# Limiting the number of outstanding feature gathers on the GpSimd queue in the edge stage

A Trainium2 kernel in raw Bass, reviewed for correctness before it was run.

## The reference

~~~python
import numpy as np
import jax
import jax.numpy as jnp
def _softmax(x, axis=-1):
    return jax.nn.softmax(x, axis=axis)
def _gelu(x):
    return jax.nn.gelu(x, approximate=True)
def _silu(x):
    return jax.nn.silu(x)
def _sigmoid(x):
    return jax.nn.sigmoid(x)
def _layernorm(x, axis=-1, eps=1e-05):
    m = jnp.mean(x, axis=axis, keepdims=True)
    v = jnp.var(x, axis=axis, keepdims=True)
    return (x - m) / jnp.sqrt(v + eps)
def _scatter_add(tgt, idx, src, axis=0):
    return tgt.at[idx].add(src)
def _segment_sum(src, seg, n):
    return jax.ops.segment_sum(src, seg, n)
kernel_name = 'mk_gnn_ffn_d1_gnn_r8_e10ea5'
def setup_inputs(seed: int=0):
    np.random.seed(seed)
    _w = jnp.asarray
    def _rec_inputs():
        import jax
        import jax.numpy as jnp
        _gk = jax.random.key(seed)
        x = -0.0001126 + 1 * jax.random.normal(jax.random.fold_in(_gk, 1), (3750, 256), jnp.float32)
        src = jax.random.randint(jax.random.fold_in(_gk, 2), (120000,), 0, 3750, jnp.int32)
        dst = jnp.minimum((3750 * jax.random.uniform(jax.random.fold_in(_gk, 3), (120000,)) ** 2.0).astype(jnp.int32), 29999)
        _o = jnp.argsort(dst, stable=True)
        src = src[_o]
        dst = dst[_o]
        edge_type_8 = jax.random.randint(jax.random.fold_in(_gk, 12), (120000,), 0, 8, jnp.int32)
        return (x, src, dst, edge_type_8)
    x, src, dst, edge_type_8 = _rec_inputs()
    def _L0_gnn_setup():
        import jax, jax.numpy as jnp
        import numpy as np
        N_NODES = 3750
        N_EDGES = 60000
        IN_FEAT = 256
        OUT_FEAT = 256
        N_RELS = 8
        N_HEADS = 4
        HEAD_DIM = OUT_FEAT // N_HEADS
        LEAKY_SLOPE = 0.2
        key = jax.random.key(seed)
        ks = jax.random.split(key, 8)
        inputs = jax.random.normal(ks[0], (N_NODES, IN_FEAT), dtype=jnp.float32)
        conv_weights = jax.random.normal(ks[1], (N_RELS, N_HEADS, IN_FEAT, HEAD_DIM), dtype=jnp.float32) * (1.0 / np.sqrt(IN_FEAT))
        attn_l = jax.random.normal(ks[2], (N_RELS, N_HEADS, HEAD_DIM), dtype=jnp.float32) * 0.1
        attn_r = jax.random.normal(ks[3], (N_RELS, N_HEADS, HEAD_DIM), dtype=jnp.float32) * 0.1
        h_bias = jax.random.normal(ks[4], (OUT_FEAT,), dtype=jnp.float32) * 0.02
        edge_src = jax.random.randint(ks[5], (N_EDGES,), 0, N_NODES, dtype=jnp.int32)
        edge_dst = jax.random.randint(ks[6], (N_EDGES,), 0, N_NODES, dtype=jnp.int32)
        edge_type = jax.random.randint(ks[7], (N_EDGES,), 0, N_RELS, dtype=jnp.int32)
        return {'inputs': inputs, 'conv_weights': conv_weights, 'attn_l': attn_l, 'attn_r': attn_r, 'h_bias': h_bias, 'edge_src': edge_src, 'edge_dst': edge_dst, 'edge_type': edge_type}
    _L0_gnn_all = _L0_gnn_setup()
    _L0_gnn_in = {k: v for k, v in _L0_gnn_all.items() if k in ('conv_weights', 'attn_l', 'attn_r', 'h_bias')}
    del _L0_gnn_all
    def _L0_ffn_setup():
        import jax, jax.numpy as jnp
        import numpy as np
        TOP_K = 2
        LN_EPS = 1e-05
        key = jax.random.key(seed)
        ks = jax.random.split(key, 8)
        B, S, D, E, H = (16, 1024, 256, 8, 1024)
        x = jax.random.normal(ks[0], (B, S, D), dtype=jnp.float32)
        Wr = jax.random.normal(ks[1], (D, E), dtype=jnp.float32) * 0.1
        br = jnp.zeros((E,), dtype=jnp.float32)
        ln_g = jnp.ones((E, D), dtype=jnp.float32)
        ln_b = jnp.zeros((E, D), dtype=jnp.float32)
        W1 = jax.random.normal(ks[2], (E, D, H), dtype=jnp.float32) * (1.0 / np.sqrt(D))
        b1 = jnp.zeros((E, H), dtype=jnp.float32)
        W2 = jax.random.normal(ks[3], (E, H, D), dtype=jnp.float32) * (1.0 / np.sqrt(H))
        b2 = jnp.zeros((E, D), dtype=jnp.float32)
        return {'x': x, 'Wr': Wr, 'br': br, 'ln_g': ln_g, 'ln_b': ln_b, 'W1': W1, 'b1': b1, 'W2': W2, 'b2': b2}
    _L0_ffn_all = _L0_ffn_setup()
    _L0_ffn_in = {k: v for k, v in _L0_ffn_all.items() if k in ('Wr', 'br', 'ln_g', 'ln_b', 'W1', 'b1', 'W2', 'b2')}
    del _L0_ffn_all
    return {'x': x, 'src': src, 'dst': dst, 'edge_type_8': edge_type_8, 'L0_gnn_conv_weights': _L0_gnn_in['conv_weights'], 'L0_gnn_attn_l': _L0_gnn_in['attn_l'], 'L0_gnn_attn_r': _L0_gnn_in['attn_r'], 'L0_gnn_h_bias': _L0_gnn_in['h_bias'], 'L0_ffn_Wr': _L0_ffn_in['Wr'], 'L0_ffn_br': _L0_ffn_in['br'], 'L0_ffn_ln_g': _L0_ffn_in['ln_g'], 'L0_ffn_ln_b': _L0_ffn_in['ln_b'], 'L0_ffn_W1': _L0_ffn_in['W1'], 'L0_ffn_b1': _L0_ffn_in['b1'], 'L0_ffn_W2': _L0_ffn_in['W2'], 'L0_ffn_b2': _L0_ffn_in['b2']}
def reference(x, src, dst, edge_type_8, L0_gnn_conv_weights, L0_gnn_attn_l, L0_gnn_attn_r, L0_gnn_h_bias, L0_ffn_Wr, L0_ffn_br, L0_ffn_ln_g, L0_ffn_ln_b, L0_ffn_W1, L0_ffn_b1, L0_ffn_W2, L0_ffn_b2):
    import jax
    import jax.numpy as jnp
    def _L0_gnn_ref(inputs, conv_weights, attn_l, attn_r, h_bias, edge_src, edge_dst, edge_type):
        import jax, jax.numpy as jnp
        import numpy as np
        N_NODES = 3750
        N_EDGES = 60000
        IN_FEAT = 256
        OUT_FEAT = 256
        N_RELS = 8
        N_HEADS = 4
        HEAD_DIM = OUT_FEAT // N_HEADS
        LEAKY_SLOPE = 0.2
        feat_all = jnp.einsum('ni,rhid->rnhd', inputs, conv_weights)
        feat_src_e = feat_all[edge_type, edge_src]
        feat_dst_e = feat_all[edge_type, edge_dst]
        el = jnp.sum(feat_src_e * attn_l[edge_type], axis=-1)
        er = jnp.sum(feat_dst_e * attn_r[edge_type], axis=-1)
        e = jax.nn.leaky_relu(el + er, negative_slope=LEAKY_SLOPE)
        m = jax.ops.segment_max(e, edge_dst, num_segments=N_NODES)
        ex = jnp.exp(e - m[edge_dst])
        denom = jax.ops.segment_sum(ex, edge_dst, num_segments=N_NODES)
        alpha = ex / denom[edge_dst]
        h = jax.ops.segment_sum(alpha[..., None] * feat_src_e, edge_dst, num_segments=N_NODES)
        h = h.reshape(N_NODES, OUT_FEAT) + h_bias
        return h
    def _L0_ffn_ref(x, Wr, br, ln_g, ln_b, W1, b1, W2, b2):
        import jax, jax.numpy as jnp
        import numpy as np
        TOP_K = 2
        LN_EPS = 1e-05
        B, S, D = x.shape
        N = B * S
        xt = x.reshape(N, D)
        logits = xt @ Wr + br
        probs = jax.nn.softmax(logits, axis=-1)
        top_p, top_idx = jax.lax.top_k(probs, TOP_K)
        weights = top_p / top_p.sum(axis=-1, keepdims=True)
        mu = xt.mean(axis=-1, keepdims=True)
        var = ((xt - mu) ** 2).mean(axis=-1, keepdims=True)
        xn = (xt - mu) * jax.lax.rsqrt(var + LN_EPS)
        xe = xn[None, :, :] * ln_g[:, None, :] + ln_b[:, None, :]
        h = jax.nn.gelu(jnp.einsum('end,edh->enh', xe, W1) + b1[:, None, :], approximate=False)
        y = jnp.einsum('enh,ehd->end', h, W2) + b2[:, None, :]
        y_tok = jnp.transpose(y, (1, 0, 2))
        sel = jnp.take_along_axis(y_tok, top_idx[:, :, None], axis=1)
        out = (weights[:, :, None] * sel).sum(axis=1)
        return out.reshape(B, S, D)
    x = x + _L0_gnn_ref(_layernorm(x, axis=-1), L0_gnn_conv_weights, L0_gnn_attn_l, L0_gnn_attn_r, L0_gnn_h_bias, src, dst, edge_type_8)
    x = x + _L0_ffn_ref(_layernorm(x, axis=-1)[None], L0_ffn_Wr, L0_ffn_br, L0_ffn_ln_g, L0_ffn_ln_b, L0_ffn_W1, L0_ffn_b1, L0_ffn_W2, L0_ffn_b2)[0]
    return x
_drawn_inputs = setup_inputs
def setup_inputs(seed=0):
    import zlib
    import numpy as np
    out = dict(_drawn_inputs(seed))
    spreads = {'L0_ffn_br': (0.0, 0.1),
     'L0_ffn_ln_g': (1.0, 0.2),
     'L0_ffn_ln_b': (0.0, 0.1),
     'L0_ffn_b1': (0.0, 0.1),
     'L0_ffn_b2': (0.0, 0.1)}
    factors = {}
    for name, (base, spread) in spreads.items():
        noise = np.random.default_rng([zlib.crc32(name.encode()), seed]).standard_normal(out[name].shape)
        drawn = base * np.exp(spread * noise) if base else spread * noise
        out[name] = jnp.asarray(drawn.astype(out[name].dtype))
    for name, factor in factors.items():
        out[name] = (out[name] * factor).astype(out[name].dtype)
    return out
~~~

## The kernel before

This version passed the check below.

Parts that the change does not touch are left out, as marked.

~~~python
from contextlib import ExitStack
import numpy as np
import concourse.bass as bass
import concourse.mybir as mybir
F32 = mybir.dt.float32
I32 = mybir.dt.int32
U32 = mybir.dt.uint32
ALU = mybir.AluOpType
ACT = mybir.ActivationFunctionType
AX = mybir.AxisListType
P = 128
N_NODES = 3750
N_EDGES = 120000
D = 256
HEADS = 4
HD = D // HEADS
RELS = 8
EXPERTS = 8
HID = 1024
TILES = -(-N_NODES // P)
ROWS = TILES * P
KD = D // P
KH = HID // P
FW = D + HEADS
UNIT = 128
BLK = 2
EBLOCKS = -(-N_EDGES // (BLK * UNIT))
CHUNK_ROWS = (EBLOCKS + 1) * BLK
PAIRS = EBLOCKS + TILES - 1
GB = 16
GU = GB * BLK
assert GU * HEADS == P
SIZES = [8] + [GB] * ((PAIRS - 18) // GB) + [10]
SHORT = GB - SIZES[0]
GROUPS = len(SIZES)
BASES = [sum(SIZES[:g]) for g in range(GROUPS)]
assert sum(SIZES) == PAIRS and all(n % 2 == 0 and 0 < n <= GB for n in SIZES)
QUAD = 4
BIG = 1.0e38
EPS = 1e-5
SLOPE = 0.2
GBUFS = 3
AHEAD = 3
LBP = 67
LBJ = EBLOCKS // LBP
assert LBP * LBJ == EBLOCKS
SLOT_TILE = 256
NODE_BUF = (GROUPS - 3) % GBUFS
assert NODE_BUF == 2
BATCHES_R = ((0, 6), (6, 16), (16, TILES))
EARLY1, EARLY2 = 5, 5
UNITS = (2 * N_NODES + EXPERTS * (P - 1)) // P
LEFT = UNITS - EARLY1 - 2 * EARLY2
N_BIG = -((EARLY1 + 2 * EARLY2 + EXPERTS - -(-2 * N_NODES // P)) // 2)
N_SMALL = LEFT - 2 * N_BIG
HALVES_OF = [1] * EARLY1 + [2] * EARLY2 + [1, 2] * 12 + [1, 2, 2] * 3
STEPS_E = len(HALVES_OF)
# ... lines 58 to 61 left out
REGION = ROWS + P
REGION_U = REGION // P
PAD_ROW = EXPERTS * REGION
NO_ROW = PAD_ROW + P
SLOTS = NO_ROW + 2 * P
IN_LAST = N_NODES - (TILES - 1) * P
W_BUFS = 3
DW = D + 2
# ... lines 70 to 73 left out
N_SLOT = max(N_BIG, N_SMALL, EARLY1, EARLY2)
C_ID, C_IOTA, C_MASKU, C_SELH, C_IOTA8, C_MASKB, C_THR, C_NUMBER, C_TILE, C_SELHT, C_TRI, C_HEAD, C_SLOT = (
    0, 128, 256, 288, 292, 300, 333, 362, 363, 392, 520, 648, 656)
C_NODE = C_SLOT + N_SLOT
C_AWAY = C_NODE + 1
C_W = C_AWAY + 2
def constants():
# ... lines 81 to 86 left out
    c[:, C_IOTA8:C_IOTA8 + RELS] = np.arange(RELS)[None, :]
    c[:, C_MASKB:C_MASKB + GB] = p[:, None] // (HEADS * BLK) == np.arange(GB)[None, :]
    c[:, C_NUMBER] = p
    c[:, C_THR:C_THR + TILES - 1] = P * (np.arange(TILES - 1)[None, :] + 1)
# ... lines 91 to 100 left out
def pair_numbers():
    n = np.full((GROUPS, GB), PAIRS, np.float32)
    for g in range(GROUPS):
        n[g, :SIZES[g]] = BASES[g] + np.arange(SIZES[g])
    return np.broadcast_to(n.reshape(1, GROUPS * GB), (TILES - 1, GROUPS * GB))
class Chain:
    def __init__(self, eng, sem):
# ... lines 108 to 110 left out
    def __call__(self, ins):
        ins.then_inc(self.sem, 1)
        self.n += 1
        self.eng.wait_ge(self.sem, self.base + self.n)
def wait_apart(pool, sem, value, carrier):
    pool.wait_ge(sem, value)
    pool.sem_inc(carrier, 1)
def mean_var(dve, step, stats, mean, var):
    even, odd = stats[:, :, 1], stats[:, :, 4]
# ... lines 120 to 124 left out
    step(dve.tensor_scalar(mean, mean, 0.5, None, ALU.mult))
def load_records(nc, sp, sb, edges, meta, g, landed, of=range(GB)):
    edge_rows = edges.rearrange("t h c e -> (t h) (c e)")
    for b in of:
        if b % 4 == 0:
            starts = nc.values_load_multi_w_load_instructions(
                sb["pair_row"][0:1, bass.ds(g, 1), b:b + 4].rearrange("a g b -> a (g b)"), engines=(mybir.EngineType.SP,),
                min_val=0, max_val=(CHUNK_ROWS - BLK) * HEADS)[1]
        at = starts[b % 4]
        sp.dma_start(meta[b * BLK * HEADS:(b + 1) * BLK * HEADS], edge_rows[bass.ds(at, BLK * HEADS), :]).then_inc(landed, 16)
def records_to_rows(dve, sb, meta, rows, g, ready, value):
    dst, src, typ = (meta[:, k * UNIT:(k + 1) * UNIT] for k in range(3))
# ... lines 137 to 155 left out
def node_stage(nc, sb, x, conv, conv_t, attn, attn_rows, edges, numbers_dram, feats, slots_x, cst_dram, bias, xb_dram):
    with ExitStack() as ctx:
        def t(name, shape, dt=F32):
            return ctx.enter_context(nc.sbuf_tensor(name, shape, dt))
        def sem(name):
            return ctx.enter_context(nc.semaphore(name))
        W = D + 2 * HEADS
        BUFS = 3
        LEAD = 3
        BATCHES = ((0, LEAD + 1), (LEAD + 1, 14), (14, TILES))
        JOBS = [(i, pair) for pair in range(4) for i in range(LEAD)] + [(i, pair) for i in range(LEAD, TILES) for pair in range(4)]
        LAST_JOB = [max(n for n, job in enumerate(JOBS) if job[0] == i) for i in range(TILES)]
# ... lines 168 to 191 left out
        stair = t("stair", [steps, 1])
        numbers = t("numbers", [steps, GROUPS * GB])
        passed = t("passed", [steps, GROUPS * GB])
        at_pair = t("at_pair", [P, GROUPS, GB])
        row = t("row", [1, GROUPS * GB])
        meta = t("meta_n", [P, 2, 3 * UNIT], I32)
        rows = t("rows_n", [P, 3, UNIT])
        psF = ctx.enter_context(nc.psum_tensor("psF", [P, BUFS, 2, 512], F32))
        psT = ctx.enter_context(nc.psum_tensor("psT", [P, 512], F32))
        psW = ctx.enter_context(nc.psum_tensor("psW", [P, 512], F32))
        assert GROUPS * GB <= 512
        cst_in, attn_in, last_in = sem("cst_in"), sem("attn_in"), sem("last_in")
        wt_in, w_in = sem("wt_in"), [sem(f"w_in{pair}") for pair in range(4)]
# ... lines 205 to 223 left out
        x_tiles = x.rearrange("(t p) f -> p t f", p=P)
        last_of = edges[0:EBLOCKS * BLK].rearrange("(p j k) h c e -> p j k h c e", j=LBJ, k=BLK)[:, :, BLK - 1, 0, 0, UNIT - 1:UNIT]
        PLAN0 = 8
        COLUMNS = [PLAN0 + 7 + 4 * g for g in range(AHEAD)]
        def on_act(n):
            return n < 16 or n % 2 == 0
        def act_done(n):
            return sum(on_act(m) for m in range(n + 1))
        def dve_done(n):
            return n + 1 - act_done(n)
# ... lines 234 to 245 left out
        with nc.Block() as block:
            @block.sync
            def _(sp):
# ... lines 249 to 252 left out
                for pair in range(4):
                    of = slice(2 * pair, 2 * pair + 2)
                    if pair == 0:
                        for k in range(KD):
                            sp.dma_start(wt[:, k], conv_t[k * P:(k + 1) * P, :].rearrange("p (r c) -> p r c", r=2)).then_inc(wt_in, 16)
                    else:
                        sp.dma_start(attn_all[:, pair - 1].rearrange("p r s c -> p (r s c)"),
                                     attn_rows[pair - 1:pair, :].to_broadcast([P, 4 * D])).then_inc(rows_in[pair - 1], 16)
# ... lines 261 to 269 left out
                for i in range(TILES):
# ... lines 271 to 277 left out
                    if dve_done(LAST_JOB[i]):
                        sp.wait_ge(copied_dve, dve_done(LAST_JOB[i]))
                    lo = RELS - 2 if i == TILES - 1 else 0
                    sp.dma_start(feats_tiles[i * P:(i + 1) * P, lo * FW:],
                                 frow[:, i % LEAD, lo:].rearrange("p r w -> p (r w)")).then_inc(row_stored[i % LEAD], 16)
# ... lines 283 to 290 left out
                    if 0 <= i + 5 - COLUMNS[0] < 4 * AHEAD:
# ... lines 292 to 294 left out
                        if g >= 2 and part == 0:
                            sp.wait_ge(rows_ready, g - 1)
                        load_records(nc, sp, sb, edges, meta[:, g % 2], g, meta_in[g], range(part * GB // 4, (part + 1) * GB // 4))
                sp.wait_ge(part_stored, 16)
                for q in range(LEAD):
# ... lines 300 to 302 left out
            @block.gpsimd
            def _(pool):
                pool.memset(acc[:], 0.0).then_inc(acc_zero, 1)
                pool.wait_ge(bias_in, 16)
                for b, (lo, hi) in enumerate(BATCHES):
                    pool.wait_ge(x_in[b], 16)
                    pool.wait_ge(std_ready, b + 1)
                    for i in range(lo, hi):
                        ins = pool.tensor_tensor(xb[:, i], xs[:, i], bias_all[:], ALU.add)
                    ins.then_inc(xb_ready, 1)
            @block.vector
            def _(dve):
# ... lines 315 to 343 left out
                def place_pairs():
                    dve.wait_ge(placed, 1)
                    flat = sb["pair_tile"][:].rearrange("p g b -> p (g b)")
                    dve.tensor_copy(flat, psW[0:1, 0:GROUPS * GB])
                    step(dve.tensor_tensor(row[:], numbers[0:1], psW[0:1, 0:GROUPS * GB], ALU.subtract))
                    dve.tensor_scalar(sb["pair_row"][:].rearrange("p g b -> p (g b)"), row[:], float(BLK * HEADS), None,
                                      ALU.mult).then_inc(pairs_ready, 1)
                    step(dve.tensor_tensor(at_pair[:], psW[:, 0:GROUPS * GB].rearrange("p (g b) -> p g b", b=GB),
                                           cst[:, C_MASKB:C_MASKB + GB].unsqueeze(1).to_broadcast([P, GROUPS, GB]), ALU.mult))
                    step(dve.tensor_reduce(sb["tile_of"][:], at_pair[:], AX.X, ALU.add))
                    step(dve.tensor_scalar(sb["tile_off"][:], sb["tile_of"][:], -float(P), None, ALU.mult))
                def rows_of(g):
                    dve.wait_ge(meta_in[g], 16 * GB)
                    if g:
                        dve.wait_ge(rowsT_ready, g)
# ... lines 359 to 451 left out
            def _(pe):
# ... lines 453 to 469 left out
                def features(n):
                    i, pair = JOBS[n]
                    if n >= BUFS:
                        if on_act(n - BUFS):
                            pe.wait_ge(copied_act, act_done(n - BUFS))
                        else:
                            pe.wait_ge(copied_dve, dve_done(n - BUFS))
                    for j in range(2):
# ... lines 478 to 497 left out
                for i in range(LEAD, TILES):
# ... lines 499 to 512 left out
                    if i == PLAN0:
                        pe.wait_ge(passed_ready, 1)
                        pe.matmul(psW[:, 0:GROUPS * GB], ones[0:steps, :], passed[:], start=True, stop=True).then_inc(placed, 1)
def edge_stage(nc, sb, edges, feats, xb, wr, br):
    with ExitStack() as ctx:
        def t(name, shape, dt=F32):
            return ctx.enter_context(nc.sbuf_tensor(name, shape, dt))
        def psum(name, shape):
            return ctx.enter_context(nc.psum_tensor(name, shape, F32))
        def sem(name):
            return ctx.enter_context(nc.semaphore(name))
        cst, acc, er_sb, pair_tile, pair_row = sb["cst"], sb["acc"], sb["er"], sb["pair_tile"], sb["pair_row"]
        ident = cst[:, C_ID:C_ID + P]
        iota = cst[:, C_IOTA:C_IOTA + P]
        masku = cst[:, C_MASKU:C_MASKU + GU]
        selh = cst[:, C_SELH:C_SELH + HEADS]
        selht = cst[0:HEADS, C_SELHT:C_SELHT + P]
        meta = t("meta", [P, 3 * UNIT], I32)
        rows = t("rows", [P, 3, UNIT])
        reset, cat, idxT, ndlT, typeT = sb["reset"], sb["cat"], sb["idxT"], sb["ndlT"], sb["typeT"]
        gath = sb["gath"]
        hot = t("hot", [P, GBUFS, GU, P])
        hotT = t("hotT", [P, 2, QUAD * P])
        er_all = t("er_all", [P, GU * RELS * HEADS // 2])
        er_e = t("er_e", [P, GU, HEADS])
        e_sb = t("e_sb", [P, 2, P])
        seg = t("seg", [P, 2, UNIT])
        dn = t("dn", [P, UNIT])
        spread = t("spread", [P, 5, GU])
        lv = t("lv", [HEADS, 8, GU + 1])
        yz = t("yz", [HEADS, 2, GU])
        first_hot = t("first_hot", [HEADS, P])
        phi_log = t("phi_log", [HEADS, 1])
        phi_diag = t("phi_diag", [HEADS, HEADS])
        yz_all = t("yz_all", [P, 2, GU])
        yz_col = t("yz_col", [P, 2])
        phi = t("phi", [P, HEADS])
        BANKS = 4
        psOT = psum("psOT", [P, 512])
        psE = psum("psE", [P, 512])
        psS = psum("psS", [P, 512])
        psA = psum("psA", [P, 512])
        psP = psum("psP", [P, BANKS, 512])
        S_ET, S_LV, S_YZ, S_PHI, S_DT = 0, 128, 288, 352, 356
        SLOTS_Q = GU // QUAD
        LAG = 3
        PQ = QUAD // BLK
        meta_in = sem("meta_in")
        gath_in = [sem(f"gath_in{r}") for r in range(GBUFS)]
        rows_ready, rowsT_ready, idx_ready = sem("rows_ready"), sem("rowsT_ready"), sem("idx_ready")
        hot_ready, hotT_ready, hotT_copied, er_done = sem("hot_ready"), sem("hotT_ready"), sem("hotT_copied"), sem("er_done")
        e_ready, eT_ready, spread_ready, lv_ready = sem("e_ready"), sem("eT_ready"), sem("spread_ready"), sem("lv_ready")
        yz_ready, yzT_ready, dn_ready, dnT_ready = sem("yz_ready"), sem("yzT_ready"), sem("dn_ready"), sem("dnT_ready")
        exp_ready, scaled, sum_ready, sum_used = sem("exp_ready"), sem("scaled"), sem("sum_ready"), sem("sum_used")
        scaled_act = sem("scaled_act")
        squared, picked = sem("squared"), sem("picked")
        v_step = sem("v_step_edges")
        carrier = sem("carrier")
        def quads(g):
            if not isinstance(g, int):
                return SLOTS_Q
            return SIZES[g] // PQ if 0 <= g < GROUPS else 0
        def pairs_before(g):
            return BASES[g] if isinstance(g, int) else g * GB - SHORT
        def quads_before(g):
            return BASES[g] // PQ if isinstance(g, int) else g * SLOTS_Q - SHORT // PQ
        def bank(g, b, r):
            return ((BASES[g] if isinstance(g, int) else GB * r - SHORT) + b) % BANKS
        def landed(g, r, n):
            if isinstance(g, int):
                return 16 * BLK * sum(SIZES[r:g + 1:GBUFS])
            return 16 * BLK * GB * (n + 1) - (16 * BLK * SHORT if r == 0 else 0)
        def freed(g, j):
            if isinstance(g, int):
                return BASES[g - GBUFS] + min(PQ * j + PQ, SIZES[g - GBUFS])
            return pairs_before(g - GBUFS) + PQ * j + PQ
        def tiles_of(engine, g, j, n):
            numbers = pair_tile[0:1, bass.ds(g, 1), PQ * j:PQ * (j + n)].rearrange("a g b -> a (g b)")
            return nc.values_load_multi_w_load_instructions(
                numbers, engines=(engine,), min_val=0, max_val=TILES - 1,
                skip_runtime_bounds_check_because="a pair's tile is a count of TILES - 1 comparisons")[1]
        def each_period(eng, body, first, last_loop):
            for g in range(first):
                body(g, g % GBUFS, g // GBUFS)
            loops = (last_loop + 1 - first) // GBUFS
            with eng.Fori(0, loops) as i:
                for k in range(first, first + GBUFS):
                    body(i * GBUFS + k, k % GBUFS, i + k // GBUFS)
            for g in range(first + GBUFS * loops, GROUPS + 1):
                body(g, g % GBUFS, g // GBUFS)
        def there(g):
            return not isinstance(g, int) or 0 <= g < GROUPS
        LAST_LOOP = GROUPS - 4
        LAST, LAST2 = GROUPS - 1, GROUPS - 2
        ACT_SCALES = [(LAST2, j) for j in range(3, SIZES[LAST2] // PQ)] + [(LAST, j) for j in range(2, SIZES[LAST] // PQ, 2)]
        ACT_Q = (6, 7)
        ACT_AT = {quad: n + 1 + (LAST2 - 1) * len(ACT_Q) for n, quad in enumerate(ACT_SCALES)}
        def by_act(g, j):
            if isinstance(g, int) and (g == 0 or g >= LAST2):
                return (g, j) in ACT_AT
            return j in ACT_Q
        def act_scaled(g, j):
            if isinstance(g, int) and g >= LAST2:
                return ACT_AT[g, j]
            return g * len(ACT_Q) - (len(ACT_Q) - ACT_Q.index(j) - 1)
        def scaled_quads(g, j):
            if isinstance(g, int) and g == 0:
                return j + 1
            if not isinstance(g, int) or g < LAST2:
                return g * (SLOTS_Q - len(ACT_Q)) - (SHORT // PQ - len(ACT_Q) + sum(q <= j for q in ACT_Q) - j - 1)
            return quads_before(g) + j + 1 - (LAST2 - 1) * len(ACT_Q) - sum(quad <= (g, j) for quad in ACT_SCALES)
        with nc.Block() as block:
            @block.sync
            def _(sp):
                load_records(nc, sp, sb, edges, meta, AHEAD, meta_in)
                def period(g, r, n):
                    if there(g + AHEAD + 1):
                        sp.wait_ge(rows_ready, g + 1)
                        load_records(nc, sp, sb, edges, meta, g + AHEAD + 1, meta_in)
                each_period(sp, period, 2, GROUPS - AHEAD - 2)
                sp.dma_start(sb["wr_sb"][:], wr.rearrange("(k p) e -> p k e", p=P)).then_inc(sb["small_in"], 16)
                sp.dma_start(sb["br_all"][:], br.to_broadcast([P, EXPERTS])).then_inc(sb["small_in"], 16)
                sp.wait_ge(sum_ready, BASES[LAST2])
                sp.wait_ge(gath_in[LAST % GBUFS], landed(LAST, LAST % GBUFS, 0))
                x_tiles = xb.rearrange("(t p) f -> p t f", p=P)
                for b, (lo, hi) in enumerate(BATCHES_R):
                    sp.dma_start(rows_of_nodes(sb)[:, lo:hi], x_tiles[:, lo:hi]).then_inc(sb["x_in"][b], 16)
            @block.gpsimd
            def _(pool):
                def gather_features(g, r, n):
                    if not there(g):
                        return
                    if not isinstance(g, int) or g >= AHEAD:
                        wait_apart(pool, idx_ready, g - (AHEAD - 1), carrier)
                    for j in range(quads(g)):
                        if not isinstance(g, int) or g >= GBUFS:
                            wait_apart(pool, sum_ready, freed(g, j), carrier)
                        for u in range(j * QUAD, (j + 1) * QUAD):
                            pool.indirect_dma_start(gath[:, r, u], None, feats,
                                                    bass.IndirectOffsetOnAxis(ap=idxT[:, r, u:u + 1], axis=0)).then_inc(gath_in[r], 16)
                each_period(pool, gather_features, GBUFS + 1, GROUPS - 2)
            @block.vector
            def _(dve):
                step = Chain(dve, v_step)
                def meta_rows(g, r):
                    dve.wait_ge(meta_in, 16 * GB * (g - (AHEAD - 1)))
                    records_to_rows(dve, sb, meta, rows, g, rows_ready, g - (AHEAD - 1))
                    step(record_marks(dve, sb, rows, g, r))
                    scale_marks(dve, sb, r)
                def meta_columns(g, r):
                    dve.wait_ge(rowsT_ready, g - (AHEAD - 1))
                    step(type_column(dve, sb, psS, r))
                    index_columns(dve, sb, psS, r).then_inc(idx_ready, 1)
                def pick_right(g, r, b):
                    half = GU // 2
                    units = half if not isinstance(g, int) or g else SIZES[0] * BLK
                    us = slice(b * half, b * half + units)
                    dve.wait_ge(er_done, quads_before(g) + min(quads(g), (b + 1) * SLOTS_Q // 2))
                    all4 = er_all[:, 0:units * RELS * HEADS].rearrange("p (u h r) -> p u h r", u=units, r=RELS)
                    step(dve.tensor_tensor(all4, psE[:, 0:units * RELS * HEADS].rearrange("p (u h r) -> p u h r", r=RELS, h=HEADS),
                                           typeT[:, r, us].unsqueeze(2).to_broadcast([P, units, HEADS, RELS]), ALU.mult))
                    dve.tensor_reduce(er_e[:, us], all4, AX.X, ALU.add).then_inc(picked, 1)
                    if b == 0:
                        dve.wait_ge(picked, g * 2 + 1)
                def logits(g, r, n):
                    dve.wait_ge(picked, g * 2 + 2)
                    dve.wait_ge(gath_in[r], landed(g, r, n))
                    e0 = e_sb[:, 0].rearrange("p (u h) -> p u h", h=HEADS)
                    step(dve.tensor_tensor(e0, gath[:, r, :, D:FW], er_e[:], ALU.add))
                    dve.scalar_tensor_tensor(e_sb[:, 1], e_sb[:, 0], SLOPE, e_sb[:, 0], ALU.mult, ALU.max).then_inc(e_ready, 1)
                def chunk_maxima(g, r):
                    fwd, bwd = reset[:, r, 0:UNIT], reset[:, r, UNIT:0:-1]
                    dve.wait_ge(eT_ready, g + 1)
                    step(dve.tensor_tensor_scan(seg[:, 0], fwd, psS[:, S_ET:S_ET + UNIT], -BIG, ALU.add, ALU.max))
                    step(dve.tensor_tensor_scan(seg[:, 1, ::-1], bwd, seg[:, 0, ::-1], -BIG, ALU.add, ALU.max))
                    step(dve.tensor_copy(cat[:, r, 0:2], seg[:, 1, 0:UNIT:UNIT - 1]))
                    dve.tensor_tensor(spread[:], cat[:, r].unsqueeze(2).to_broadcast([P, 5, GU]),
                                      masku.unsqueeze(1).to_broadcast([P, 5, GU]), ALU.mult).then_inc(spread_ready, 1)
                def chain_maxima(g):
                    lf, ll, kf, kl, fp = (psS[0:HEADS, S_LV + k * GU:S_LV + (k + 1) * GU] for k in range(5))
                    k_last, r_last = lv[:, 0], lv[:, 1]
                    go_on, no_go, single, both, m_first, tail = (lv[:, k] for k in range(2, 8))
                    used = SIZES[g] * BLK if isinstance(g, int) else GU
                    dve.wait_ge(lv_ready, g + 1)
                    step(dve.tensor_copy(k_last[:, 1:GU + 1], kl))
# ... lines 698 to 751 left out
                step(dve.memset(lv[:, 5, GU:GU + 1], 0.0))
                used = SIZES[0] * BLK
                assert used <= GU // 2
                dve.memset(gath[:, 0, used:, D:FW], 0.0)
# ... lines 756 to 759 left out
                STEPS = 29
# ... lines 761 to 786 left out
                def period(g, r, n):
                    if not there(g):
                        return
                    if isinstance(g, int) and g == LAST:
                        last_period(g, r, (r - 1) % GBUFS)
                        return
                    if not isinstance(g, int) or 1 <= g <= LAST_LOOP + 1:
                        if not prologue:
                            prologue.append(step.base + step.n)
# ... lines 796 to 829 left out
                    scale(g, r, 3)
                    if isinstance(g, int) and g == LAST2:
                        sums2, = load_tiles(g, 2, 1)
                        add(g, 2, r, sums2)
                    if there(g + 1):
                        logits(g + 1, rn, n if r < GBUFS - 1 else n + 1)
                    assert isinstance(g, int) or step.n == STEPS, step.n
                each_period(dve, period, 2, LAST_LOOP)
            @block.scalar
            def _(act):
                def one_hot(g, r, j):
                    if j >= quads(g):
                        return
                    if j == 0 and (not isinstance(g, int) or g >= AHEAD):
                        act.wait_ge(idx_ready, g - (AHEAD - 1))
                    if not isinstance(g, int) or g >= GBUFS:
                        act.wait_ge(sum_ready, freed(g, j))
                    for k in range(QUAD):
# ... lines 848 to 875 left out
                def period(g, r, n):
                    if not there(g):
                        return
                    for s in range(SLOTS_Q):
# ... lines 880 to 885 left out
                        if s + 3 < SLOTS_Q:
                            one_hot(g + 1, (r + 1) % GBUFS, s + 3)
                        else:
                            one_hot(g + 2, (r + 2) % GBUFS, s + 3 - SLOTS_Q)
                        if s + 2 < SLOTS_Q:
                            copy(g + 1, s + 2)
                        else:
                            copy(g + 2, s + 2 - SLOTS_Q)
                        if s >= 4 and (not isinstance(g, int) or 0 < g < LAST2):
                            if s == 4:
                                act.wait_ge(exp_ready, g + 1)
                            scale(g, r, ACT_Q[s // 2 - 2], (s % 2,))
                    if isinstance(g, int) and g >= LAST2:
                        act.wait_ge(exp_ready, g + 1)
                        for j in range(quads(g)):
# ... lines 901 to 904 left out
            def _(pe):
# ... lines 906 to 910 left out
                def turn(g, r, j):
                    if j >= quads(g):
                        return
                    pe.wait_ge(hot_ready, quads_before(g) + j + 1)
                    if j or not isinstance(g, int) or g > 0:
                        pe.wait_ge(hotT_copied, quads_before(g) + j)
                    for k in range(QUAD):
# ... lines 918 to 926 left out
                def right_logits(g, j):
                    if not 0 <= j < quads(g):
                        return
                    W = RELS * HEADS
# ... lines 931 to 936 left out
                    for k in range(QUAD):
                        u = j * QUAD + k
                        ins = pe.matmul(psE[:, u * W % 512:u * W % 512 + W], hotT[:, j % 2, k * P:(k + 1) * P],
                                        tables[k // BLK], start=True, stop=True)
                    ins.then_inc(er_done, 1)
                def total(g, r, j):
                    if j >= quads(g):
                        return
                    if by_act(g, j):
                        pe.wait_ge(scaled_act, act_scaled(g, j))
                    else:
                        pe.wait_ge(scaled, scaled_quads(g, j))
                    for b in range(PQ * j, PQ * j + PQ):
                        if not isinstance(g, int) or pairs_before(g) + b >= BANKS:
                            pe.wait_ge(sum_used, pairs_before(g) + (b - BANKS + 1))
                        for u in range(b * BLK, (b + 1) * BLK):
                            ins = pe.matmul(psP[:, bank(g, b, r), 0:FW], hot[:, r, u], gath[:, r, u],
                                            start=u % BLK == 0, stop=u % BLK == BLK - 1)
                        ins.then_inc(sum_ready, 1)
                for j in range(SLOTS_Q):
# ... lines 957 to 989 left out
                def period(g, r, n):
                    if not there(g):
                        return
                    if isinstance(g, int) and g == LAST:
                        last_period(g, r, (r - 1) % GBUFS)
                        return
                    def slot(s):
                        if s + 2 < SLOTS_Q:
                            turn(g + 1, (r + 1) % GBUFS, s + 2)
                        else:
                            turn(g + 2, (r + 2) % GBUFS, s + 2 - SLOTS_Q)
                        if s + 1 < SLOTS_Q:
# ... lines 1002 to 1004 left out
                        if s < SLOTS_Q - LAG:
                            total(g - 1, (r - 1) % GBUFS, s + LAG)
                        else:
                            total(g, r, s - (SLOTS_Q - LAG))
                    pe.wait_ge(e_ready, g + 1)
# ... lines 1010 to 1026 left out
def step_index(n):
    if n < FIRST3:
        return n
    at = HALVES_OF[FIRST3:n].count(HALVES_OF[n])
    return FIRST3 + (at if HALVES_OF[n] == 2 else N_BIG + at)
def route_expert_stage(nc, sb, experts1, experts2, b2, slots_x, out):
    with ExitStack() as ctx:
        def t(name, shape, dt=F32):
            return ctx.enter_context(nc.sbuf_tensor(name, shape, dt))
        def sem(name):
            return ctx.enter_context(nc.semaphore(name))
        NB = len(BATCHES_R)
        SIZE = [hi - lo for lo, hi in BATCHES_R]
        BT = max(SIZE)
        E = EXPERTS
        N = STEPS_E
        HALVES = SLOT_TILE // P
        BANKS = 4
        RING = 6
# ... lines 1046 to 1095 left out
        AT_H = 2 * HALVES * DW
        AT_X = AT_H + 2 * KH * SLOT_TILE
        AT_Y = AT_X + 2 * KD * SLOT_TILE
# ... lines 1099 to 1103 left out
        psX = ctx.enter_context(nc.psum_tensor("psX", [P, 2, 512], F32))
        psH = ctx.enter_context(nc.psum_tensor("psH", [P, BANKS, 512], F32))
        psY = ctx.enter_context(nc.psum_tensor("psY", [P, 2, 512], F32))
        ROUTING = 4
# ... lines 1108 to 1121 left out
        scattered = [sem(f"scattered{b}") for b in range(NB)]
        carrier, pads_in, pads_known = sem("carrier_r"), sem("pads_in"), sem("pads_known")
        w1_in = [sem(f"w1_in{q}") for q in range(W_BUFS)]
        w2_in = [sem(f"w2_in{q}") for q in range(W_BUFS)]
# ... lines 1126 to 1131 left out
        def running(amount):
            return [sum(amount(n) for n in range(m)) for m in range(N + 1)]
        def per_bank(n):
            return 512 // (HALVES_OF[n] * P)
# ... lines 1136 to 1143 left out
        def x_bank(n):
            return 0 if n < ROUTING else n % 2
        def y_bank(n, j):
            return 0 if n < ROUTING else (halves_before[n] + j) % 2
        def pair_bank(p):
            return p % 2 if p < BATCHES_R[2][0] // 2 else 1
# ... lines 1150 to 1158 left out
        with nc.Block() as block:
            @block.sync
            def _(sp):
# ... lines 1162 to 1218 left out
                for b in range(NB):
                    sp.wait_ge(out_stored[b], 32 if b == NB - 1 else 16)
            @block.gpsimd
            def _(pool):
                tile_of_batch = [b for b in range(NB) for _ in range(SIZE[b])]
                def scatter(n):
                    b = tile_of_batch[n]
                    wait_apart(pool, xn_ready, n + 1, carrier)
                    if n == BATCHES_R[b][0]:
                        wait_apart(pool, slots_ready, b + 1, carrier)
                    for k in range(2):
                        pool.indirect_dma_start(slots_x, bass.IndirectOffsetOnAxis(ap=slot_i[:, k, n:n + 1], axis=0),
                                                xn[:, n, k], None).then_inc(scattered[b], 16)
                def add(n):
                    if n == 0:
                        pool.wait_ge(out_stored[0], 16)
                    if n == FIRST2:
                        pool.wait_ge(out_stored[1], 16)
                    if n == FIRST3:
                        pool.wait_ge(out_stored[2], 32)
                    if n > 0:
                        pool.wait_ge(y_added[1 - n % 2], added_before[1 - n % 2][n] * 16)
                    for j in range(HALVES_OF[n]):
                        wait_apart(pool, y_scaled, halves_before[n] + j + 1, carrier)
                        pool.indirect_dma_start(out, bass.IndirectOffsetOnAxis(ap=node[:, n % RING, j], axis=0), yrow[:, n % 2, j], None,
                                                compute_op=ALU.add).then_inc(y_added[n % 2], 16)
                pool.memset(ones[:], 1.0).then_inc(ones_ready, 1)
                for b in range(NB):
                    ins = pool.memset(keep[b][:, :, 1:], 1.0)
# ... lines 1248 to 1250 left out
                ADDS_AFTER = {10: [0], 13: [1], 15: [2], 18: [3], 22: [4]}
# ... lines 1252 to 1257 left out
                for q in range(2):
                    pool.wait_ge(y_added[q], added_before[q][N] * 16)
            @block.tensor
            def _(pe):
# ... lines 1262 to 1290 left out
                def turn(n):
                    pe.wait_ge(row_in[n % 2], (n // 2) * 16 + 16)
                    if n >= 1:
                        pe.wait_ge(xe_ready, n - 1 if n > ROUTING else n)
                    for k in range(KD):
                        for j in range(HALVES_OF[n]):
# ... lines 1297 to 1299 left out
                def first_layer(n, of=range(KH)):
# ... lines 1301 to 1304 left out
                    for m in of:
                        g, at = divmod(m, together)
                        before = groups_before[n] + g - BANKS
                        if at == 0 and before >= 0:
                            pe.wait_ge(h_used, sum(group_sizes[:before + 1]))
                        for k in range(KD):
                            ins = pe.matmul(psH[:, bank(n, g), at * slots(n):(at + 1) * slots(n)], w1(n, k, m),
# ... lines 1312 to 1314 left out
                def second_layer(n, of=range(KH)):
# ... lines 1316 to 1319 left out
                    for j in range(HALVES_OF[n]):
                        if of[0] == 0 and before + j >= 1:
                            pe.wait_ge(y_copied, before + j - 1 if before + j > ROUTING else before + j)
                        if before + j == ROUTING + 1:
                            pe.wait_ge(counts_read, NB)
# ... lines 1325 to 1672 left out
def build(nc, ins, out):
    feats = nc.dram_tensor("feats", (ROWS * RELS, FW), F32, kind="Internal").ap()
    slots_x = nc.dram_tensor("slots_x", (SLOTS, DW), F32, kind="Internal").ap()
    xb = nc.dram_tensor("xb", (ROWS, D), F32, kind="Internal").ap()
    with ExitStack() as ctx:
        def keep(name, shape, dt=F32):
            return ctx.enter_context(nc.sbuf_tensor(name, shape, dt))
# ... lines 1680 to 1698 left out
        sb["small_in"] = ctx.enter_context(nc.semaphore("small_in"))
        sb["x_in"] = [ctx.enter_context(nc.semaphore(f"x_in_r{b}")) for b in range(len(BATCHES_R))]
        edge_stage(nc, sb, ins["edges"], feats, xb, ins["wr"], ins["br"])
        route_expert_stage(nc, sb, ins["experts1"], ins["experts2"], ins["b2"], slots_x, out)
def kernel(x, src, dst, edge_type_8, L0_gnn_conv_weights, L0_gnn_attn_l, L0_gnn_attn_r, L0_gnn_h_bias, L0_ffn_Wr,
# ... lines 1704 to 1736 left out
    ins = {name: nc.dram_tensor(f"in_{name}", a.shape, mybir.dt.from_np(a.dtype), kind="ExternalInput").ap()
           for name, a in arrays.items()}
    out = nc.dram_tensor("out", (ROWS + P, D), F32, kind="ExternalOutput").ap()
# ... lines 1740 to 1743 left out
~~~

## The change

The edge stage fetches each group's feature rows with up to 32 indirect gathers issued back to back from GpSimd. The change bounds how many gathers of one group are outstanding, with `FLYING = 2`. Before gather `u` it waits on the ring slot's own `gath_in[r]` semaphore until gather `u - FLYING` is counted. A new helper `landed_before` gives the semaphore's value at the start of the group, for unrolled and looped groups alike.

~~~diff
--- before.py
+++ after.py
@@ -556,8 +556,9 @@
         S_ET, S_LV, S_YZ, S_PHI, S_DT = 0, 128, 288, 352, 356
         SLOTS_Q = GU // QUAD
         LAG = 3
         PQ = QUAD // BLK
+        FLYING = 2
         meta_in = sem("meta_in")
         gath_in = [sem(f"gath_in{r}") for r in range(GBUFS)]
         rows_ready, rowsT_ready, idx_ready = sem("rows_ready"), sem("rowsT_ready"), sem("idx_ready")
         hot_ready, hotT_ready, hotT_copied, er_done = sem("hot_ready"), sem("hotT_ready"), sem("hotT_copied"), sem("er_done")
@@ -581,8 +582,12 @@
         def landed(g, r, n):
             if isinstance(g, int):
                 return 16 * BLK * sum(SIZES[r:g + 1:GBUFS])
             return 16 * BLK * GB * (n + 1) - (16 * BLK * SHORT if r == 0 else 0)
+        def landed_before(g, r, n):
+            if isinstance(g, int):
+                return 16 * BLK * sum(SIZES[r:g:GBUFS])
+            return 16 * BLK * GB * n - (16 * BLK * SHORT if r == 0 else 0)
         def freed(g, j):
             if isinstance(g, int):
                 return BASES[g - GBUFS] + min(PQ * j + PQ, SIZES[g - GBUFS])
             return pairs_before(g - GBUFS) + PQ * j + PQ
@@ -647,8 +652,10 @@
                     for j in range(quads(g)):
                         if not isinstance(g, int) or g >= GBUFS:
                             wait_apart(pool, sum_ready, freed(g, j), carrier)
                         for u in range(j * QUAD, (j + 1) * QUAD):
+                            if u >= FLYING:
+                                wait_apart(pool, gath_in[r], landed_before(g, r, n) + 16 * (u - FLYING + 1), carrier)
                             pool.indirect_dma_start(gath[:, r, u], None, feats,
                                                     bass.IndirectOffsetOnAxis(ap=idxT[:, r, u:u + 1], axis=0)).then_inc(gath_in[r], 16)
                 each_period(pool, gather_features, GBUFS + 1, GROUPS - 2)
             @block.vector
~~~

## The check

The check is the build for the chip, then a run in the instruction-level simulator with its race detector on. The run must end, and the outputs must be finite and agree with the reference within bounds. The ways it can end:

A. it passes
B. a data race: two accesses to the same memory (SBUF, PSUM or DRAM) that nothing orders, a PSUM bank conflict among them
C. a semaphore race: a wait that different increments can meet, or an increment or clear that is not ordered with a wait and can change what the wait sees
D. deadlock or hang: instructions wait on each other for ever, whether the build finds the cycle, the simulator stops, or the run times out
E. NaN or inf turns up in an output or on the way
F. wrong values: finite, but they differ from the reference by more than the check allows
G. a read of memory that was never written or still holds another tile's data, or an access out of bounds
H. the build refuses the kernel: no space, an operand or instruction that the hardware rules do not allow, or a check of the builder such as low-precision accumulation
I. the chip stops the program with an error

## The review, before the run

**Sizes.** `EBLOCKS` is 469, `TILES` 30 and `PAIRS` 498. `SIZES` is [8] + 30×16 + [10], so `GROUPS` is 32. Each group issues `quads(g) * QUAD` = 2·SIZES[g] gathers: 16, then 32 each, then 20 in the last. Each gather adds 16 to `gath_in[r]`.

**Base value (safe).**
- The unrolled form sums `SIZES[r:g:GBUFS]`, which leaves out `g` itself. It gives 0 for g = 0..2 and 32·8 = 256 for g = 3.
- The looped form gives 512·2 − 256 = 768 for g = 6 (n = 2, r = 0). That equals 32·(8+16).
- The loop makes (30+1−4)//3 = 9 trips, covering g = 4..30 with n = g//3. The tail g = 31 (r = 1) uses the unrolled form: 32·160 = 5120.

No base is off by a group.

**Deadlock (safe).** The largest target inside a full group is base + 16·30, after 31 gathers have been issued. Every target is therefore below what is already issued, and the gathers need nothing later from GpSimd in order to land. `sum_ready` and `idx_ready` keep their old waits. `carrier` gains about 30 per group, roughly 930 in all, and nothing visible waits on it. `gath_in` itself already passes 5000.

**Buffer reuse (safe).** Writes to `gath[:, r, u]` are still guarded by `wait_apart(pool, sum_ready, freed(g, j), carrier)`. That PE progress follows `logits`, which waits for `landed(g, r, n)`, the whole earlier group. So `gath_in[r]` really stands at the base when a group starts. DVE's wait, and SP's wait on the last group, are for full totals and stay exact.

**Values, shapes, memory (safe).** No operand, index or arithmetic changes. No consumer reads `gath` on the strength of the new waits.

**What the new wait can be met by (least trusted).** The line is `wait_apart(pool, gath_in[r], landed_before(g, r, n) + 16 * (u - FLYING + 1), carrier)`.

Take g = 0, r = 0, u = 2. The wait asks for `gath_in[0] >= 16`. Gathers 0 and 1 have both been issued with no wait between them, and both increment `gath_in[0]`, so 32 increments are outstanding for a target of 16.

The Trainium skill's DMA page says a transfer's 16 increments come from separate DMA engines that finish independently. It also says that two DMAs in flight on one semaphore can fill each other's count, and asks for one semaphore per in-flight slot. So 16 may mean gather 0 alone, gather 1 alone, or part of each. Sharing the GpSimd queue does not order their completions.

The same holds at every later `u`: the target is base + 16·(u−1) while base + 16·u is outstanding. The wait does not establish that gather `u-2` has landed. With `FLYING = 1` the target would equal everything issued, and it would be exact.

The code before the change avoided this form. `gath_in` was waited on only for whole-group totals, with no further gather outstanding on that semaphore. Elsewhere, `y_added` is split by parity, `copied_act` is kept apart from `copied_dve`, and `scaled_act` apart from `scaled`.

The ambiguous wait is only a throttle, so values should stay right even when it passes early. A race detector that examines semaphore waits can still object, at the first group's third gather. The change passes only if the detector treats same-queue completions as ordered, or ignores waits that guard no data.

**Chances.** A 22%, B 3%, C 68%, D 3%, E 0.5%, F 1%, G 0.5%, H 1.5%, I 0.5%.

Forecast: C

## The result

The version failed with a semaphore race.

~~~text
SemaphoreRace: Pool (I-4430) waits for semaphore $151 gath_in0 >= 16, which can be met by Pool (I-4425) (incremented it to 16) and also by Pool (I-4428) (incremented it to 32): on hardware the wait may pass after either.
~~~

## The repair

A later version passed the same check. Against the failing version:

~~~diff
--- before.py
+++ after.py
@@ -551,19 +551,18 @@
         psOT = psum("psOT", [P, 512])
         psE = psum("psE", [P, 512])
         psS = psum("psS", [P, 512])
         psA = psum("psA", [P, 512])
         psP = psum("psP", [P, BANKS, 512])
         S_ET, S_LV, S_YZ, S_PHI, S_DT = 0, 128, 288, 352, 356
         SLOTS_Q = GU // QUAD
         LAG = 3
         PQ = QUAD // BLK
-        FLYING = 2
         meta_in = sem("meta_in")
         gath_in = [sem(f"gath_in{r}") for r in range(GBUFS)]
         rows_ready, rowsT_ready, idx_ready = sem("rows_ready"), sem("rowsT_ready"), sem("idx_ready")
         hot_ready, hotT_ready, hotT_copied, er_done = sem("hot_ready"), sem("hotT_ready"), sem("hotT_copied"), sem("er_done")
         e_ready, eT_ready, spread_ready, lv_ready = sem("e_ready"), sem("eT_ready"), sem("spread_ready"), sem("lv_ready")
         yz_ready, yzT_ready, dn_ready, dnT_ready = sem("yz_ready"), sem("yzT_ready"), sem("dn_ready"), sem("dnT_ready")
         exp_ready, scaled, sum_ready, sum_used = sem("exp_ready"), sem("scaled"), sem("sum_ready"), sem("sum_used")
         scaled_act = sem("scaled_act")
         squared, picked = sem("squared"), sem("picked")
@@ -577,22 +576,18 @@
             return BASES[g] if isinstance(g, int) else g * GB - SHORT
         def quads_before(g):
             return BASES[g] // PQ if isinstance(g, int) else g * SLOTS_Q - SHORT // PQ
         def bank(g, b, r):
             return ((BASES[g] if isinstance(g, int) else GB * r - SHORT) + b) % BANKS
         def landed(g, r, n):
             if isinstance(g, int):
                 return 16 * BLK * sum(SIZES[r:g + 1:GBUFS])
             return 16 * BLK * GB * (n + 1) - (16 * BLK * SHORT if r == 0 else 0)
-        def landed_before(g, r, n):
-            if isinstance(g, int):
-                return 16 * BLK * sum(SIZES[r:g:GBUFS])
-            return 16 * BLK * GB * n - (16 * BLK * SHORT if r == 0 else 0)
         def freed(g, j):
             if isinstance(g, int):
                 return BASES[g - GBUFS] + min(PQ * j + PQ, SIZES[g - GBUFS])
             return pairs_before(g - GBUFS) + PQ * j + PQ
         def tiles_of(engine, g, j, n):
             numbers = pair_tile[0:1, bass.ds(g, 1), PQ * j:PQ * (j + n)].rearrange("a g b -> a (g b)")
             return nc.values_load_multi_w_load_instructions(
                 numbers, engines=(engine,), min_val=0, max_val=TILES - 1,
                 skip_runtime_bounds_check_because="a pair's tile is a count of TILES - 1 comparisons")[1]
@@ -647,22 +642,21 @@
                 def gather_features(g, r, n):
                     if not there(g):
                         return
                     if not isinstance(g, int) or g >= AHEAD:
                         wait_apart(pool, idx_ready, g - (AHEAD - 1), carrier)
                     for j in range(quads(g)):
                         if not isinstance(g, int) or g >= GBUFS:
                             wait_apart(pool, sum_ready, freed(g, j), carrier)
                         for u in range(j * QUAD, (j + 1) * QUAD):
-                            if u >= FLYING:
-                                wait_apart(pool, gath_in[r], landed_before(g, r, n) + 16 * (u - FLYING + 1), carrier)
                             pool.indirect_dma_start(gath[:, r, u], None, feats,
                                                     bass.IndirectOffsetOnAxis(ap=idxT[:, r, u:u + 1], axis=0)).then_inc(gath_in[r], 16)
+                        pool.engine_nop()
                 each_period(pool, gather_features, GBUFS + 1, GROUPS - 2)
             @block.vector
             def _(dve):
                 step = Chain(dve, v_step)
                 def meta_rows(g, r):
                     dve.wait_ge(meta_in, 16 * GB * (g - (AHEAD - 1)))
                     records_to_rows(dve, sb, meta, rows, g, rows_ready, g - (AHEAD - 1))
                     step(record_marks(dve, sb, rows, g, r))
                     scale_marks(dve, sb, r)
~~~

## Which parts matter

Each of these was run through the same check:

- only the part of the repair at lines 656 to 660 (from `if u >= FLYING:`) of the failing version: passed the check

## Why

The fault is the pair of lines under `if u >= FLYING:`, where GpSimd waits on the semaphore that its own outstanding gathers all increment.

For g = 0 and r = 0 the order in code is as follows:
1. Gather `u = 0` is issued with `.then_inc(gath_in[r], 16)`.
2. Gather `u = 1` is issued the same way. `FLYING = 2` exempts both from the wait.
3. Before gather `u = 2`, GpSimd waits on `gath_in[0]`. `landed_before(0, 0, 0)` is 0, so the target is 0 + 16 · (2 − 2 + 1) = 16.

At that wait 32 increments have been promised for a target of 16. Nothing orders the increments of gather 1 after all those of gather 0. Either one can bring the count to 16.

The tool message says this: `gath_in0 >= 16` "can be met by Pool (I-4425) (incremented it to 16) and also by Pool (I-4428) (incremented it to 32)". A target of 16 on `gath_in[0]` arises only here, because the next group on that ring slot, g = 3, starts from 32 · 8 = 256. So I-4430 is the wait before gather `u = 2` of group 0. The two instructions that increment the semaphore are gathers 0 and 1.

By arithmetic, every later `u` has the same shape: the target is base + 16 · (u − 1) while base + 16 · u is promised. The message names only the first such wait. The base values in `landed_before` are right and play no part.

The Trainium skill, page "DMA: Bandwidth & Descriptors", gives the mechanism. The 16 increments of one transfer come from engines that finish independently, so two DMAs in flight on one semaphore can fill each other's count.

**The repair.** Deleting the `if u >= FLYING:` line and its `wait_apart` removes the fault. `gath_in[r]` is then waited on in the code shown only for totals of whole groups, `landed(g, r, n)`. The next gathers into that slot are held by `sum_ready` until the readers' wait has passed, so all the gathers counted in such a total must land for it to be met.

The run of the part at lines 656 to 660 passed. That part takes out the wait and also adds `pool.engine_nop()` after each quad. It leaves `FLYING` and `landed_before` in place, so deleting those two definitions is only tidying.

The `engine_nop` was not run apart from the deletion. The version before the change has neither the wait nor the nop, and it passed. The check therefore does not need the nop.

This is a cure in the sense that the ambiguous wait is gone, not hidden. It also gives up the limit on outstanding gathers by completion count. Nothing shown says whether `engine_nop` paces the gathers, or what it does to time.

A form that keeps a limit of two would give each ring slot two semaphores by the parity of `u`. Each would have one gather outstanding when it is waited on, and the consumers would wait on both. This is not run.

## On a chip

On a chip the wait could indeed pass before gather `u - 2` has landed: the Trainium skill, page "DMA: Bandwidth & Descriptors", describes completions of two DMAs filling one semaphore's count. By the code shown, wrong values would not be expected, because the wait guards no data: reuse of `gath` is held by `sum_ready` and its readers wait for the full `landed` total. What would be lost is what the wait was for: neither which gathers have landed nor a limit of two unfinished gathers follows from it, since the missing increments may be spread over several gathers. No chip run is shown.

## The review in hindsight

The review was right, and it placed the objection where the tool did, "at the first group's third gather".

The deciding step was to compare what the wait asks for with what had already been issued: "so 32 increments are outstanding for a target of 16". It did not stop once the base values came out correct. It also refused to take the shared GpSimd queue as an order of completion: "Sharing the GpSimd queue does not order their completions."

It kept two questions apart. Data safety was closed through `freed` and `landed`, which led it away from B and F. The meaning of the wait itself was left open, which led to C. Its remark that the earlier code waited on `gath_in` only for whole-group totals agrees with the repair, which goes back to that. No real flaw appears in the chain of argument.

## What to carry to other kernels

When a change adds a wait on a DMA semaphore, add up every increment that can be issued to it, by any engine, before the wait passes, and ask whether the target equals that whole sum. A target below the sum can be met by different transfers when nothing orders their completions, even when one engine issued them in order and even when the wait is only a throttle that guards no data. To follow single transfers in flight, use one semaphore per in-flight slot, as the Trainium skill's page "DMA: Bandwidth & Descriptors" advises, or wait for the full total with nothing further issued on that semaphore until the wait has passed.
